# A change to a kernel

A Trainium2 kernel in raw Bass. Each change is traced through the code before it is run; then its result is given, and at the end why.

## The inputs

From the reference program:

~~~python
kernel_name = 'mk_xattn_ffn_d1_seqx_r8_42ee46'
~~~

The reference program's inputs, by name, type and shape:

~~~text
x: float32 [16, 100, 256]
ctx_2048: float32 [16, 1444, 256]
L0_xattn_Wq: float32 [256, 256]
L0_xattn_bq: float32 [256]
L0_xattn_Wkv: float32 [256, 512]
L0_xattn_bkv: float32 [512]
L0_xattn_Wp: float32 [256, 256]
L0_xattn_bp: float32 [256]
L0_ffn_Wr: float32 [256, 8]
L0_ffn_br: float32 [8]
L0_ffn_W1: float32 [256, 1024]
L0_ffn_b1: float32 [1024]
L0_ffn_W2: float32 [1024, 256]
L0_ffn_b2: float32 [256]
L0_ffn_A1: float32 [8, 16, 256]
L0_ffn_B1: float32 [8, 1024, 16]
L0_ffn_A2: float32 [8, 16, 1024]
L0_ffn_B2: float32 [8, 256, 16]
~~~

## The kernel

This version passes the check below. Parts that the changes do not touch are left out, as marked.

~~~python
from contextlib import ExitStack
import concourse.bass as bass
import numpy as np
from concourse import mybir
F32 = mybir.dt.float32
BF16 = mybir.dt.bfloat16
F16 = mybir.dt.float16
ALU = mybir.AluOpType
ACT = mybir.ActivationFunctionType
AX = mybir.AxisListType
RMAX = bass.bass_isa.ReduceOp.max
ds = bass.ds
P = 128
BATCH, SEQ, D = 16, 100, 256
H, HD = 16, 16
NQ = BATCH * SEQ
NK = 16 * 1444
E, R, FF = 8, 16, 1024
# ... lines 19 to 26 left out
INT_STEP = 2.0 ** -24
# ... lines 28 to 33 left out
K_STEPS = NK // STEP
# ... lines 35 to 37 left out
LOOP_N = (STEPS - 1 - RING - LOOP_AT) // RING
BODIES = 12
CHUNKS = 2 * BODIES
CSTEP = 962
CSIZE = NK - (CHUNKS - 1) * CSTEP
CHALF = CSIZE // 2
JOBS = 2 * QT_TILES
BLOCKS, BODY_C = 4, 3
QB = NQ // BLOCKS
GROUPS, GT = 15, 4
BTILES = GROUPS * GT
TILES = BODY_C * BTILES + 1
# ... lines 50 to 56 stand in the diff
REGIONS = [(0, REGION), (REGION, REGION), (2 * REGION, NK - 2 * REGION)]
KROWS = ((0, 0), (16, 0), (32, 0), (48, 1), (64, 1), (80, 2))
QROWS = ((0, 0), (16, 1), (32, 2), (48, 0), (64, 1), (80, 0))
NROW = 6 * HD
MROW = NROW + 3
SROWS = (0, 16, 32, 64, 80, 96)
HALVES = ((0, 48), (64, 112))
QS_PARTS = ((0, 7), (7, QT_TILES))
VCH = 20
VPARTS = GROUPS // 5
SLOTS_BLOCK = BODY_C * JOBS + 2
SLOTS_HEAD = BLOCKS * SLOTS_BLOCK + 2
assert sum(JOBS_AT) == JOBS and CSIZE % 2 == 0 and DUP == 64
# ... lines 70 to 95 left out
def build(nc, x, ctx, Wq, bq, Wkv, bkv, Wp, bp, Wr, br, W1, b1, W2, b2, A1, B1, A2, B2, out):
    stack = ExitStack()
    with stack:
        def sem(name):
            return stack.enter_context(nc.semaphore(name))
        def dram(name, shape, dt):
            return nc.dram_tensor(name, shape, dt, kind="Internal").ap()
        def tensors(st):
            return lambda name, shape, dt: st.enter_context(nc.sbuf_tensor(name, shape, dt))
        kT_d = dram("kT_parts", (3, D, NK), BF16)
        qT_d = dram("qT_parts", (3, D, XTILES * P), BF16)
        qi_d = dram("q_int", (D, NQP), BF16)
        v32_d = dram("v_float", (TILES * P, D), F32)
        v_d = dram("v_int", (H * 9, P, VCH * HD), F16)
        vx_d = dram("v_int_last", (H, P, HD), F16)
        x_rows, ctx_rows = x.rearrange("b s d -> (b s) d"), ctx.rearrange("b s d -> (b s) d")
        psum = stack.enter_context(nc.psum_tensor("psum", [P, 8, 512], F32))
# ... lines 113 to 120 stand in the diff
        vinv = sb("vinv", [P, D], F32)
        vmax = sb("vmax", [P, D], F32)
        qint = sb("qint", [P, QT_TILES, D], BF16)
        qintT = sb("qintT", [P, DC, NQP], BF16)
        qstep = sb("qstep", [P, H, XTILES], F32)
        O = sb("O", [SEQ, BLOCKS * H + 1, BLOCKS, HD], F32)
        with ExitStack() as st:
            sb = tensors(st)
            src = sb("src", [P, RING, TPS, D], F32)
            srcT = sb("srcT", [P, RING, DC, STEP], F32)
            kv = sb("kv", [P, RING, TPS, 2 * D], F32)
            kq = sb("kq", [P, RING, TPS * H, HD], F32)
# ... lines 133 to 141 left out
            xn = sb("xn", [P, XTILES, D], F32)
            xsq = sb("xsq", [P, QT_TILES, D], F32)
            stat = sb("stat", [P, 3, QT_TILES], F32)
        with ExitStack() as st:
            sb = tensors(st)
            K3 = sb("K3", [P, 2, NK], BF16)
            QT = sb("QT", [P, 3, NQP], BF16)
            QS = sb("QS", [P, NQP], BF16)
            K1 = sb("K1", [P, 2, 512], BF16)
            mpart = sb("mpart", [P, QT_TILES, CHUNKS], F32)
            mx = sb("mx", [P, 3, QT_TILES], F32)
            m3 = sb("m3", [P, 3, QT_TILES], BF16)
# ... lines 154 to 161 stand in the diff
                y = sb("y", [P, YR, GT, QB], F32)
                yx = sb("yx", [P, QB], F32)
                xh = sb("xh", [P, YR, GT, QB], F16)
                xhx = sb("xhx", [P, QB], F16)
            with ExitStack() as st2:
                sb = tensors(st2)
                vin = sb("vin", [P, VCH, D], F32)
                vo = sb("vo", [P, H, VCH, HD], F16)
                vinx = sb("vinx", [P, D], F32)
                vox = sb("vox", [P, H, HD], F16)
        with ExitStack() as st:
            sb = tensors(st)
# ... lines 174 to 184 left out
            combS = sb("combS", [E, QB], F32)
            sel_e = sb("sel_e", [E, E, P], F32)
            combB = sb("combB", [P, E, QB], F32)
# ... lines 188 to 196 left out
            t1d = sb("t1d", [P, E, QB], F32)
            mix = sb("mix", [P, FC, QB], F32)
            t2s = sb("t2s", [P, 2, QB], F32)
            res = sb("res", [SEQ, BLOCKS, D], F32)
            iota_i = sb("iota_i", [SEQ, E], mybir.dt.int32)
            with ExitStack() as st2:
# ... lines 203 to 205 left out
                oT = sb("oT", [P, DC, QB], F32)
# ... lines 207 to 210 left out
            with ExitStack() as st2:
                sb = tensors(st2)
                act_a = sb("act_a", [P, AR, QB], F32)
                act_c = sb("act_c", [P, CR, QB], F32)
        pool_passed, sp_passed, pe_passed = sem("pool_passed"), sem("sp_passed"), sem("pe_passed")
        weights_in, x_in, ident_ready, zeroed = sem("weights_in"), sem("x_in"), sem("ident_ready"), sem("zeroed")
# ... lines 217 to 237 left out
        main_init, ones_ready, ring_init = sem("main_init"), sem("ones_ready"), sem("ring_init")
        s1_ready, s1_free = sem("s1_ready"), sem("s1_free")
        m_step, m3_ready, mt_copied = sem("m_step"), sem("m3_ready"), sem("mt_copied")
        s2_ready, exp_done = sem("s2_ready"), sem("exp_done")
        summed, summed_x = sem("summed"), sem("summed_x")
        rounded_y, rounded_yx = sem("rounded_y"), sem("rounded_yx")
        table_ready = sem("table_ready")
        pv_done, pv_done_x = sem("pv_done"), sem("pv_done_x")
        evicted, rsum_done = sem("evicted"), sem("rsum_done")
# ... lines 247 to 254 left out
        p_ready, a_ready, c_made, mixed = sem("p_ready"), sem("a_ready"), sem("c_made"), sem("mixed")
        t2_done_c, t2_copied, rows_ready, block_done = sem("t2_done_c"), sem("t2_copied"), sem("rows_ready"), sem("block_done")
        def wait_prep_stores(eng):
            for r in range(RING):
                last = Step(STEPS - 1 - (STEPS - 1 - r) % RING)
                eng.wait_ge(k_stored[r], 48 * last.uses(r))
                eng.wait_ge(v_stored[r], 16 * last.uses(Q_STEPS + (r - Q_STEPS) % RING))
        def kv_psum(j):
            return psum[:, 2 + j, :]
        ct_psum, kt_psum = psum[:, 0:2, :], psum[:, 6:8, :]
        def qi_psum(c):
            return psum[:, 2 * c:2 * c + 2, :].rearrange("p a n -> p (a n)").bitcast(BF16)
# ... lines 267 to 274 stand in the diff
            return BODY_C * GROUPS * block_of(h, b) + GROUPS * c
        def tiles_before(h, b, c):
            return TILES * block_of(h, b) + 1 + BTILES * c
        def body_of(h, b, c):
            return BODIES * h + BODY_C * b + c
        PRO_SLOTS = BODIES * JOBS + 2
        def s1_at(h, b, c, pass1):
            if pass1:
                return PRO_SLOTS + SLOTS_HEAD * h + SLOTS_BLOCK * b + JOBS * c
            return PRO_SLOTS + SLOTS_HEAD * (H - 1) + 2 * b
        def bodies(eng, body, head_start=lambda h, pass1: None):
            with eng.Fori(0, H - 1) as h:
                head_start(h, True)
                with eng.Fori(0, BLOCKS) as b:
                    body(h, b, 0, True)
                    with eng.Fori(1, BODY_C) as c:
                        body(h, b, c, True, later=True)
                body(h, None, None, True)
            head_start(H - 1, False)
            with eng.Fori(0, BLOCKS) as b:
                body(H - 1, b, 0, False)
                with eng.Fori(1, BODY_C) as c:
                    body(H - 1, b, c, False, later=True)
        FW = 16 * (10 + E + E * DC)
        T2 = psum[:, 4:6, 0:QB]
# ... lines 300 to 302 left out
        def pool_after(pool):
            pool.wait_ge(s1_free, 2 + s1_at(H - 1, BLOCKS, 0, False) + 2)
            pool.memset(b2n[:], 0.0).then_inc(b2n_zero, 1)
            pool.iota(iota_i[:], pattern=[[1, E]], base=0, channel_multiplier=0).then_inc(f_const, 1)
# ... lines 307 to 309 left out
            pool.affine_select(out=sel_e[:], in_=sel_e[:], compare_op=ALU.not_equal, fill=1.0, base=0,
                               pattern=[[-1, E], [0, P]], channel_multiplier=1).then_inc(f_const, 1)
            seen = 2
            for step, value in ((0, 1.0), (1, -1.0)):
                for r in range(R):
                    m = mask_d[:, step:E]
                    pool.affine_select(out=m, in_=m, compare_op=ALU.not_equal, fill=value, base=-r,
                                       pattern=[[-R, E - step]], channel_multiplier=1).then_inc(f_zero, 1)
                    seen += 1
                    pool.wait_ge(f_zero, seen)
            pool.sem_inc(f_const, 1)
            with pool.Fori(0, BLOCKS) as b:
                for i in range(ITEMS):
                    f, e, _ = item(i)
                    pool.wait_ge(c_made, AR + ITEMS * b + i + 1)
                    if e == 0:
                        if i < 2:
                            pool.wait_ge(block_done, b)
                        pool.sem_inc(pool_passed, 1)
# ... lines 329 to 333 left out
        def act_after(act):
            act.wait_ge(w_turned, 1)
            act.activation(a1T[:], psum[:, 0, 0:D].rearrange("p (c n) -> p c n", c=DC), ACT.Copy).then_inc(w_ready, 1)
            act.wait_ge(w_turned, 2)
            act.activation(b1T[:].rearrange("p (c n) -> p c n", c=2), psum[:, 1:3, :], ACT.Copy, scale=LORA_SCALE)\
                .then_inc(w_ready, 1)
            for b in range(BLOCKS):
                act.wait_ge(o_turned, b + 1)
                act.wait_ge(o_proj, b)
                act.activation(oT[:], psum[:, 6:8, 0:QB], ACT.Copy).then_inc(oT_ready, 1)
            act.wait_ge(ln2_step, 7)
            act.activation(st2n[:, 2, :], st2n[:, 1, :], ACT.Sqrt).then_inc(ln2_root, 1)
            for b in range(BLOCKS):
                act.wait_ge(h_turned, b + 1)
                act.activation(hT[:, :, b * QB:(b + 1) * QB], psum[:, 6:8, 0:QB], ACT.Copy).then_inc(hT_ready, 1)
            act.wait_ge(r_step, 3)
            act.activation(lg[:, 1, :, :], lg[:, 0, :, :], ACT.Exp).then_inc(r_exp, 1)
            act.wait_ge(comb_turned, 1)
            act.activation(combT[:].rearrange("p (b n) -> p b n", b=BLOCKS), psum[0:E, 0:4, 0:QB], ACT.Copy)\
                .then_inc(combT_ready, 1)
            with act.Fori(0, BLOCKS) as b:
                for e in range(E):
# ... lines 356 to 358 left out
                    act.activation(combB[:, e, :], psum[:, e % 4, 0:QB], ACT.Copy).then_inc(combB_ready, 1)
                for i in range(ITEMS):
# ... lines 361 to 363 left out
                    act.activation(act_a[:, i % AR, :], psum[:, bank, 0:QB], ACT.Gelu_apprx_tanh, bias=b1c[:, f:f + 1])\
# ... lines 365 to 367 left out
                act.activation(t2s[:], T2, ACT.Copy).then_inc(t2_copied, 1)
        def dve_after(dve):
# ... lines 370 to 372 left out
            for hh in range(H):
                last = dve.tensor_tensor(attn[:, :, hh * HD:(hh + 1) * HD], rows[:, :, hh, :],
                                         vscale[0:SEQ, hh * HD:(hh + 1) * HD].unsqueeze(1).to_broadcast([SEQ, BATCH, HD]),
# ... lines 376 to 381 left out
            dve.tensor_copy(a2T[:].rearrange("p (a c) n -> p a (c n)", a=2), psum[:, 3:5, :]).then_inc(w_ready, 1)
            dve.wait_ge(w_turned, 4)
            dve.tensor_scalar(b2x[:].rearrange("p a n -> p (a n)"), psum[:, 5, :], LORA_SCALE, None, ALU.mult)\
                .then_inc(w_ready, 1)
            for b in range(BLOCKS):
                dve.wait_ge(o_proj, b + 1)
                at = 2 * (b % 2)
                dve.tensor_tensor(x1[:, BLOCKS * b:BLOCKS * (b + 1), :], psum[0:SEQ, at:at + 2, :].rearrange("p a (s n) -> p (a s) n", n=D),
# ... lines 390 to 420 left out
            then(dve.tensor_tensor(lg[:, 0, :, :], psum[0:SEQ, 4, 0:BATCH * E].rearrange("p (t e) -> p t e", e=E),
# ... lines 422 to 445 left out
            with dve.Fori(0, BLOCKS) as b:
                dve.wait_ge(combT_ready, 1)
                dve.tensor_copy(combS[:], combT[:, ds(b * QB, QB)]).then_inc(combS_ready, 1)
                dve.wait_ge(t1_ready, b + 1)
                for e in range(E):
                    last = dve.tensor_scalar(t1d[:, e, :], psum[:, 6, 0:QB], mask_d[:, e:e + 1], None, ALU.mult)
# ... lines 452 to 464 left out
                dve.tensor_tensor(res[:], psum[0:SEQ, 6:8, :].rearrange("p a (s n) -> p (a s) n", n=D),
                                  x1[:, ds(BLOCKS * b, BLOCKS), :], ALU.add).then_inc(block_done, 1)
        def pe_after(pe):
            pe.wait_ge(fw_in, FW)
            pe.wait_ge(s1_free, 2 + s1_at(H - 1, BLOCKS, 0, False) + 2)
            for c in range(DC):
                last = pe.transpose(psum[:, 0, c * P:(c + 1) * P], a1[:, c * P:(c + 1) * P], identf[:])
            last.then_inc(w_turned, 1)
            for c in range(FC):
                last = pe.transpose(psum[:, 1 + c // 4, c % 4 * P:(c % 4 + 1) * P], b1n[:, c, :, :].rearrange("p e r -> p (e r)"), identf[:])
            last.then_inc(w_turned, 1)
            for c in range(FC):
                last = pe.transpose(psum[:, 3 + c // 4, c % 4 * P:(c % 4 + 1) * P], a2[:, c * P:(c + 1) * P], identf[:])
            last.then_inc(w_turned, 1)
            for half in range(2):
                for c in range(DC):
                    last = pe.transpose(psum[:, 5, (half * DC + c) * P:(half * DC + c + 1) * P],
# ... lines 482 to 484 left out
            for b in range(BLOCKS):
                if b >= 1:
                    pe.wait_ge(oT_ready, b)
                for c in range(DC):
                    for s in range(BLOCKS):
                        last = pe.transpose(psum[:, 6 + c, s * SEQ:(s + 1) * SEQ], attn[:, BLOCKS * b + s, c * P:(c + 1) * P],
# ... lines 491 to 497 left out
                for s in range(BLOCKS):
                    for c in range(DC):
                        last = pe.matmul(psum[0:SEQ, 2 * (b % 2) + s // 2, s % 2 * D:(s % 2 + 1) * D],
                                         oT[:, c, s * SEQ:(s + 1) * SEQ], wp[:, c, :], start=(c == 0), stop=(c == DC - 1),
                                         skip_group_check=True)
                last.then_inc(o_proj, 1)
            pe.wait_ge(ln2_step, 9)
            for b in range(BLOCKS):
                if b >= 1:
                    pe.wait_ge(hT_ready, b)
                for c in range(DC):
                    for s in range(BLOCKS):
                        last = pe.transpose(psum[:, 6 + c, s * SEQ:(s + 1) * SEQ], attn[:, BLOCKS * b + s, c * P:(c + 1) * P],
                                            identf[0:SEQ, 0:SEQ])
                last.then_inc(h_turned, 1)
            for t in range(BATCH):
                pe.wait_ge(hT_ready, t // BLOCKS + 1)
                for c in range(DC):
                    last = pe.matmul(psum[0:SEQ, 4, t * E:(t + 1) * E], hT[:, c, t * SEQ:(t + 1) * SEQ], wr[:, c, :],
                                     start=(c == 0), stop=(c == DC - 1), skip_group_check=True)
# ... lines 518 to 520 left out
            for t in range(BATCH):
                last = pe.transpose(psum[0:E, t // 4, t % 4 * SEQ:(t % 4 + 1) * SEQ], lg[:, 3, t, :], identf[0:SEQ, 0:SEQ])
            last.then_inc(comb_turned, 1)
            pe.wait_ge(combT_ready, 1)
            pe.sem_inc(c_made, AR)
            pe.sem_inc(mixed, CR)
            pe.sem_inc(t2_done_c, CR // BATCH_I)
            def t2_batch(b, k):
# ... lines 529 to 531 left out
                for f2 in range(2):
                    for g in range(4):
                        i = BATCH_I * k + 2 * g + f2
                        f, e, _ = item(i)
                        last = pe.matmul(psum[32 * g:32 * g + R, 4 + e // 4, 0:QB], a2T[:, f, e * R:(e + 1) * R],
                                         act_c[:, i % CR, :], start=(f == 0), stop=(f == FC - 1), skip_group_check=True)
                last.then_inc(t2_done_c, 1)
            with pe.Fori(0, BLOCKS) as b:
                pe.wait_ge(block_done, b)
                for c in range(DC):
                    last = pe.matmul(psum[:, 6, 0:QB], a1T[:, c, :], hT[:, c, ds(b * QB, QB)], start=(c == 0), stop=(c == DC - 1))
                last.then_inc(t1_ready, 1)
                pe.wait_ge(combS_ready, b + 1)
                for e in range(E):
                    if e >= 4:
                        pe.wait_ge(combB_ready, E * b + e - 3)
                    pe.matmul(psum[:, e % 4, 0:QB], sel_e[:, e, :], combS[:], start=True, stop=True)\
# ... lines 549 to 551 left out
                for k in range(ITEMS // BATCH_I):
                    for i in range(BATCH_I * k, BATCH_I * (k + 1)):
                        f, e, bank = item(i)
                        if e == 0:
                            if i >= 4 * E:
                                pe.wait_ge(a_ready, ITEMS * b + i - 4 * E + 2 * E)
                            for c in range(DC):
                                pe.matmul(psum[:, bank, 0:QB], w1[:, c, f * P:(f + 1) * P], hT[:, c, ds(b * QB, QB)],
                                          start=(c == 0), stop=False, skip_group_check=True)
                        else:
                            pe.wait_ge(a_ready, ITEMS * b + i - 1)
                        pe.matmul(psum[:, bank, 0:QB], b1T[:, f * P:(f + 1) * P], t1d[:, e, :], start=False, stop=True,
                                  skip_group_check=True).then_inc(p_ready, 1)
# ... lines 565 to 569 left out
                for s in range(BLOCKS):
                    at = psum[0:SEQ, 6 + s // 2, s % 2 * D:(s % 2 + 1) * D]
                    cols = slice(s * SEQ, (s + 1) * SEQ)
                    for f in range(FC):
                        pe.matmul(at, mix[:, f, cols], w2[:, f, :], start=(f == 0), stop=False, skip_group_check=True)
                    for half in range(2):
                        pe.matmul(at, t2s[:, half, cols], b2x[:, half, :], start=False, stop=False, skip_group_check=True)
                    last = pe.matmul(at, combS[:, cols], b2_r[:], start=False, stop=True, skip_group_check=True)
# ... lines 578 to 580 left out
        def _(sp):
# ... lines 582 to 588 left out
            def key_row(k):
                if k.i is None and k.first == STEPS - 1:
                    return NK - STEP
                return (k.n - Q_STEPS) * STEP
            def load(k):
# ... lines 594 to 597 left out
                sp.dma_start(src[:, k.r, :, :], ctx_rows[ds(key_row(k), STEP), :].rearrange("(t p) d -> p t d", p=P))\
                    .then_inc(src_in[k.r], 16)
            def store_v(k):
# ... lines 601 to 606 left out
                else:
                    sp.dma_start(v32_d[ds(key_row(k), STEP), :].rearrange("(t p) d -> p t d", p=P),
                                 kv[:, k.r, :, D:2 * D]).then_inc(v_stored[k.r], 16)
            def store_k(k):
                if not has(k):
                    return
                for i, made in enumerate((part0, part1, part2)):
                    sp.wait_ge(made, k.n + 1)
                    sp.sem_inc(sp_passed, 1)
# ... lines 616 to 618 left out
                    elif k.i is None and k.first == STEPS - 1:
                        new = STEP - NK % STEP
                        dst = kT_d[i, :, NK - STEP + new:NK]
                    else:
                        dst = kT_d[i, :, ds(key_row(k), STEP)]
# ... lines 624 to 636 left out
            def load_region(head, parity, r):
                at, size = REGIONS[r]
                for row, i in KROWS:
                    sp.dma_start(K3[row:row + HD, parity, at:at + size],
                                 kT_d[i, ds(head * HD, HD), at:at + size]).then_inc(k_in[r], 16)
            def load_q(head, ring):
                for row, i in QROWS:
                    sp.dma_start(QT[row:row + HD, ring, :], qT_d[i, ds(head * HD, HD), 0:NQP]).then_inc(q_in, 16)
            def load_qs(head, piece):
                first, end = QS_PARTS[piece]
                for row in SROWS:
                    sp.dma_start(QS[row:row + HD, first * P:end * P], qi_d[ds(head * HD, HD), first * P:end * P])\
                        .then_inc(qs_in[piece], 16)
            def load_k1(head, cp, j):
                for k, (top, end) in enumerate(HALVES):
                    keys = ds((2 * cp + j) * CSTEP + k * CHALF, CHALF)
                    sp.dma_start(K1[top:end, j, 0:CHALF], kT_d[:, ds(head * HD, HD), keys]).then_inc(k1_in[j], 16)
# ... lines 654 to 667 left out
            with sp.Fori(0, 9) as c:
                sp.wait_ge(vo_ready, c)
                sp.dma_start(vin[:], v32_d[ds(c * VCH * P, VCH * P), :].rearrange("(t p) d -> p t d", p=P))\
# ... lines 671 to 676 left out
                sp.dma_start(v_d.rearrange("(h c) p n -> c p h n", c=9)[ds(c, 1), :, :, :].rearrange("c p h n -> (c p) h n"),
# ... lines 678 to 693 left out
            for q in range(VPARTS):
                sp.dma_start(vwin[:, q, :, :].rearrange("p t d -> p (t d)"), v_d[q, :, :]).then_inc(v_in[q], 16)
            sp.dma_start(vxw[:], vx_d[0, :, :]).then_inc(vxw_in, 16)
            def next_values(h, b, c, last, head_end):
                carry = 0 if last else (BODY_C * b + c + 1) // BODIES
                base = s1_at(h, b, c, True) + 2
                nxt = BODY_C * b + c + 1
                head = h + 1 + nxt // BODIES
                for q in range(VPARTS):
                    if not last and q == 0:
                        after_job(base + QT_TILES - 1)
                        load_k1(head % H, nxt % BODIES, 0)
                    if not last and q == 1 and head_end:
                        after_job(base + QT_TILES + QS_PARTS[0][1] - 1)
                        load_qs((h + 2) % H, 0)
                    if not last and q == 2:
                        after_job(base + JOBS - 1)
# ... lines 711 to 713 left out
                    sp.wait_ge(pv_done, YR + groups_before(h, b, c) + 5 * (q + 1))
                    sp.dma_start(vwin[:, q, :, :].rearrange("p t d -> p (t d)"),
                                 v_d[ds((h + carry) * 9 + 3 * ((c + 1) % BODY_C) + q, 1), :, :]
                                 .rearrange("a p n -> (a p) n")).then_inc(v_in[q], 16)
            def blocks(h, b, last, refill):
                head = (h if last else h + (b + 1) // BLOCKS)
                for c in range(BODY_C):
                    next_values(h, b, c, last, refill and c == BODY_C - 1)
                    if c == 0:
                        sp.wait_ge(pv_done_x, block_of(h, b) + 1)
                        sp.dma_start(vxw[:], vx_d[ds(head, 1), :, :].rearrange("a p n -> (a p) n"))\
# ... lines 725 to 752 left out
            sp.wait_ge(b2n_zero, 1)
            for e in range(E):
                sp.dma_start(b1n[:, :, e, :], B1[e].rearrange("(c p) r -> p c r", p=P)).then_inc(fw_in, 16)
            for e in range(E):
                for c in range(DC):
                    sp.dma_start(b2n[:, c, e // 4, e % 4, 0:R], B2[e, c * P:(c + 1) * P, :]).then_inc(fw_in, 16)
            with sp.Fori(0, BLOCKS) as b:
                sp.wait_ge(block_done, b + 1)
                sp.dma_start(out.rearrange("b s d -> s b d")[:, ds(BLOCKS * b, BLOCKS), :], res[:]).then_inc(out_stored, 16)
            sp.wait_ge(out_stored, 16 * BLOCKS)
        @block.gpsimd
        def _(pool):
# ... lines 765 to 786 stand in the diff
                    pool.wait_ge(inv_done, k.n + 1)
                    if k.i is not None or k.first >= RING:
                        pool.wait_ge(k_turned, k.n - RING + 1)
                    view = kv[:, k.r, :, 0:D].rearrange("p t (h d) -> p t h d", h=H)
                    out3 = kq[:, k.r, :, :].rearrange("p (t h) d -> p t h d", t=TPS)
                    for t in range(TPS):
                        last = pool.tensor_tensor(
                            out3[:, t, :, :], view[:, t, :, :],
                            kinv[:, k.r, t * H:(t + 1) * H].unsqueeze(2).to_broadcast([P, H, HD]), ALU.mult)
                    last.then_inc(scaled, 1)
                    pool.wait_ge(rounded_k, k.n + 1)
                    if k.i is None and k.first < Q_STEPS:
                        pool.wait_ge(qi_kept, k.first + 1)
                    pool.tensor_tensor(kq[:, k.r, :, :], kq[:, k.r, :, :],
                                       kscale[:, k.r, :].unsqueeze(2).to_broadcast([P, TPS * H, HD]), ALU.mult)\
# ... lines 802 to 822 left out
            pool.memset(vox[0:DUP, :, :], 0.0).then_inc(vx_zero, 1)
            two_ones = float(np.array([0x3F803F80], np.uint32).view(np.float32)[0])
            for parity in range(2):
                pool.memset(K3[NROW:MROW, parity, :].bitcast(F32), two_ones).then_inc(ones_ready, 1)
            pool.wait_ge(vx_stored, 16)
            pool.wait_ge(vo_stored, 16 * 9)
            pool.wait_ge(ones_ready, 2)
            pool.memset(y[:, YR - LAG_SUM:YR, :, :], 1.0).then_inc(ring_init, 1)
            pool.memset(xh[:, YR - LAG_PV:YR, :, :], 0.0).then_inc(ring_init, 1)
            pool.wait_ge(ring_init, 2)
            def body(h, b, c, pass1, later=False):
# ... lines 834 to 845 stand in the diff
                        .then_inc(rounded_y, 1)
            bodies(pool, body)
            pool_after(pool)
        @block.scalar
        def _(act):
            act.wait_ge(ln_step, 6)
            act.activation(stat[:, 2, :], stat[:, 1, :], ACT.Sqrt).then_inc(ln_root, 1)
            act.wait_ge(weights_in, 64)
            act.mul(wq[:], wq[:], HD ** -0.5).then_inc(wq_scaled, 1)
            act.mul(bq_r[:], bq_r[:], HD ** -0.5).then_inc(wq_scaled, 1)
            def slot(k):
                j = k + 1
                if has(j):
# ... lines 859 to 861 left out
                    act.activation(srcT[:, j.r, :, :], ct_psum, ACT.Copy).then_inc(src_copied, 1)
                j = k + -1
                if has(j):
# ... lines 865 to 868 left out
                    act.activation(part[0][:, j.r, :, :], kt_psum, ACT.Copy).then_inc(part0, 1)
                    act.wait_ge(rest0, j.n + 1)
                    act.activation(part[1][:, j.r, :, :], rest[:, j.r, :, :], ACT.Copy).then_inc(part1, 1)
            prep_slots(act, slot)
            act.wait_ge(qi_turned, 1)
            for c in range(DC):
                act.activation(qintT[:, c, :], qi_psum(c)[:, 0:NQP], ACT.Copy).then_inc(qi_copied, 1)
            def mt_copy(head, at):
                act.wait_ge(s1_ready, at + 2)
                act.wait_ge(m_in, 16 * head)
                act.activation(mT[:], psum[0:3 * QT_TILES, 0, :].bitcast(BF16)[:, 0:P], ACT.Copy)\
                    .then_inc(mt_copied, 1)
                act.wait_ge(mt_copied, head + 1)
                act.sem_inc(s1_free, 2)
                act.dma_start(QT[NROW:MROW, head % 3, :].rearrange("r (t c) -> r t c", c=P), mT[:]).then_inc(m_in, 16)
# ... lines 884 to 892 stand in the diff
                    mt_copy(h + 1, s1_at(h, BLOCKS, 0, True))
                    return
                if not later:
# ... lines 896 to 926 stand in the diff
            dve.tensor_scalar(stat[:, 1, :], stat[:, 0, :], 1.0 / D, None, ALU.mult).then_inc(ln_step, 1)
            dve.wait_ge(ln_step, 2)
            dve.tensor_tensor(xq, xq, stat[:, 1, :].unsqueeze(2).to_broadcast([P, QT_TILES, D]), ALU.subtract)\
                .then_inc(ln_step, 1)
            dve.wait_ge(ln_step, 3)
            dve.tensor_tensor(xsq[:], xq, xq, ALU.mult).then_inc(ln_step, 1)
            dve.wait_ge(ln_step, 4)
            dve.tensor_reduce(stat[:, 0, :], xsq[:], AX.X, ALU.add).then_inc(ln_step, 1)
            dve.wait_ge(ln_step, 5)
            dve.tensor_scalar(stat[:, 1, :], stat[:, 0, :], 1.0 / D, EPS, ALU.mult, ALU.add).then_inc(ln_step, 1)
            dve.wait_ge(ln_root, 1)
# ... lines 938 to 983 left out
                    if query:
                        dve.tensor_scalar(qstep[:, :, TPS * k.first:TPS * (k.first + 1)],
                                          kscale[:, k.r, :].rearrange("p (t h) -> p h t", t=TPS), -1.0, None, ALU.mult)\
                            .then_inc(qs_kept, 1)
                        n = min(TPS, QT_TILES - TPS * k.first)
                        dve.wait_ge(rounded_k, k.n + 1)
                        dve.tensor_copy(qint[:, TPS * k.first:TPS * k.first + n, :].rearrange("p t d -> p (t d)"),
                                        kq[:, k.r, 0:n * H, :].rearrange("p h d -> p (h d)")).then_inc(qi_kept, 1)
            prep_slots(dve, slot)
            dve.wait_ge(v_absmax, 1)
            dve.tensor_scalar(vscale[:], vabs[:], 1.0 / QMAX, SMIN, ALU.mult, ALU.max).then_inc(v_scaled, 1)
# ... lines 995 to 1002 stand in the diff
                dve.tensor_reduce(mpart[:, t, ds(2 * cp + j, 1)], s1_buf(n)[:, :, 0:CHALF], AX.XY, ALU.max)\
                    .then_inc(s1_free, 1)
            def maxima(head, at):
                dve.wait_ge(s1_free, 2 + at)
                steps = 6 * head
                dve.tensor_reduce(mx[:, 0, :], mpart[:], AX.X, ALU.max).then_inc(m_step, 1)
                dve.wait_ge(m_step, steps + 1)
                dve.tensor_tensor(mx[:, 2, :], mx[:, 0, :],
                                  qstep[:, ds(head, 1), 0:QT_TILES].rearrange("p a t -> p (a t)"), ALU.mult).then_inc(m_step, 1)
                dve.wait_ge(m_step, steps + 2)
                dve.tensor_scalar(mx[:, 1, :], mx[:, 2, :], float(np.log(PMAX)), None, ALU.add).then_inc(m_step, 1)
# ... lines 1014 to 1036 left out
            def outputs(B, at, n):
                dve.wait_ge(s1_ready, at + n + 2)
                view = s1_buf(n)[0:SEQ, 0, 0:32 * BLOCKS].rearrange("p (s k) -> p s k", k=32)
                dve.reciprocal(rsum[:], view[:, :, HD]).then_inc(rsum_done, 1)
                dve.wait_ge(rsum_done, B + 1)
                dve.tensor_tensor(O[:, ds(B, 1), :, :].rearrange("p a s d -> p (a s) d"), view[:, :, 0:HD],
                                  rsum[:].unsqueeze(2).to_broadcast([SEQ, BLOCKS, HD]), ALU.mult).then_inc(s1_free, 2)
            def body(h, b, c, pass1, later=False):
# ... lines 1045 to 1048 left out
                if later:
                    at = at + 2
                n = done = 0
                for s in range(GROUPS):
                    if pass1:
                        for _ in range(JOBS_AT[s]):
                            job(BODY_C * b + c, done % QT_TILES, done // QT_TILES, at, n)
                            n += 1
                            done += 1
                    if not later and s == EPI_SLOT:
                        outputs(block_of(h, b), at, n)
                        n += 2
            dve.wait_ge(ring_init, 2)
            bodies(dve, body)
            outputs(BLOCKS * H, s1_at(H - 1, BLOCKS, 0, False), 0)
            dve_after(dve)
# ... lines 1065 to 1071 stand in the diff
            def slot(k):
                j = k + 1
                if has(j):
                    query = j.i is None and j.first < Q_STEPS
                    if not query:
                        pe.wait_ge(src_in[j.r], 16 * j.uses(Q_STEPS + (j.r - Q_STEPS) % RING))
                    if j.i is not None or j.first >= 1:
                        pe.wait_ge(src_copied, j.n)
                    for c in range(DC):
                        for t in range(TPS):
                            rows = xn[:, TPS * j.first + t, c * P:(c + 1) * P] if query else src[:, j.r, t, c * P:(c + 1) * P]
                            last = pe.transpose(ct_psum[:, c, t * P:(t + 1) * P], rows, identf[:])
# ... lines 1084 to 1114 left out
            def job(head, cp, t, j, at, n, first=False):
                if t == 0:
                    pe.wait_ge(k1_in[j], 32 * (BODIES * head + cp + 1))
                for piece in range(2):
                    if first and j == 0 and t == QS_PARTS[piece][0]:
                        pe.wait_ge(qs_in[piece], 96 * (head + 1))
                pe.wait_ge(s1_free, at + n + 1)
                for k in range(2):
                    top, end = HALVES[k]
                    last = pe.matmul(s1_buf(n)[:, k, 0:CHALF], QS[top:end, t * P:(t + 1) * P], K1[top:end, j, 0:CHALF],
                                     start=True, stop=True)
                last.then_inc(s1_ready, 1)
            def maxima(head, at):
                pe.wait_ge(m3_ready, head + 1)
# ... lines 1129 to 1140 stand in the diff
            with pe.Fori(0, BODIES) as cp:
                for n in range(JOBS):
                    job(0, cp, n % QT_TILES, n // QT_TILES, JOBS * cp, n, first=True)
            maxima(0, PRO_SLOTS - 2)
            pe.wait_ge(ones_ready, 2)
# ... lines 1146 to 1174 stand in the diff
                    maxima(h + 1, s1_at(h, BLOCKS, 0, True))
                    return
                at = s1_at(h, b, c, pass1)
                if later:
                    at = at + 2
                T = tiles_before(h, b, c)
                queries = QT[0:MROW, h % 3, ds(b * QB, QB)]
                done = extra = 0
                def score_tile(s, j):
# ... lines 1184 to 1190 stand in the diff
                    for _ in range(count if pass1 else 0):
                        job(h + 1, BODY_C * b + c, done % QT_TILES, done // QT_TILES, at, done + extra, not later)
# ... lines 1193 to 1229 stand in the diff
            def head_start(h, pass1):
                pe.wait_ge(m_in, 16 * (h + 1))
                pe.wait_ge(q_in, 96 * (h + 1))
                for r in range(3):
# ... lines 1234 to 1244 stand in the diff
        'L0_ffn_Wr', 'L0_ffn_br', 'L0_ffn_W1', 'L0_ffn_b1', 'L0_ffn_W2', 'L0_ffn_b2', 'L0_ffn_A1', 'L0_ffn_B1',
        'L0_ffn_A2', 'L0_ffn_B2']
_OUTS = [((16, 100, 256), 'float32')]
def kernel(**inputs):
    import numpy as _np
    import concourse.bacc as _bacc
    from concourse import mybir as _mybir
    from concourse.bass_utils import run_bass_kernel_spmd as _run
    nc = _bacc.Bacc("TRN2", target_bir_lowering=False, num_devices=1)
    arrays, args = {}, []
    for name in _INS:
        a = _np.ascontiguousarray(inputs[name])
# ... lines 1257 to 1265 left out
~~~

## The check

Each version is built for the chip and then run in the instruction-level simulator with its race detector on. The run must end, and the outputs must be finite and agree with the reference within bounds. A version can fail by a data race, a semaphore race, a deadlock, NaN or inf, wrong values, a read of memory that it has not written, or a refusal by the build. The simulator fills memory that was never written with NaN and refuses most reads of bytes that still belong to an earlier tile. The race detector takes semaphore waits and drains, with what follows from them, as order. Queue order serves between TensorE's matmuls and transposes, except in the row-tile case below; on another engine it does not order a compute instruction's write after an earlier compute instruction's read, whatever the distance. It also counts as data races, when nothing orders them, two engines on one PSUM bank and 32-partition quadrant, reads included; two matmuls from different row tiles of one tiling mode into one bank and quadrant; and two Pool instructions in which different Q7 cores both read or both write the same 16 partitions, the cores being counted from each operand's start partition. A wait on an engine's compute instruction covers its earlier compute instructions. Most reads of SBUF or PSUM bytes last written under another tensor's name are refused, padding included.

## Change 1, to the kernel above

~~~diff
--- before.py
+++ after.py
@@ -50,7 +50,8 @@
 LASTK = NK - P
 DUP = BODY_C * BTILES * P - LASTK
 YR = 5
-LAG_SUM, LAG_PV = 2, 3
+LAG_SUM, LAG_PV = 1, 2
+S2_RING = 3
 SINGLE = (2, 6, 10, 14)
 JOBS_AT = [1 if s in SINGLE else 2 for s in range(GROUPS)]
 REGION = BTILES * P
@@ -113,8 +114,8 @@
         sb = tensors(stack)
         identf = sb("identf", [P, P], F32)
         identb = sb("identb", [P, P], BF16)
-        ones = sb("ones", [P, 1], F32)
-        ones_x = sb("ones_x", [P, 1], F32)
+        ones = sb("ones", [P, HD + 1], F32)
+        ones_x = sb("ones_x", [P, HD + 1], F32)
         sel = sb("sel", [P, HD + 1], F32)
         vabs = sb("vabs", [P, D], F32)
         vscale = sb("vscale", [P, D], F32)
@@ -154,8 +155,7 @@
             mT = sb("mT", [3 * QT_TILES, P], BF16)
             vwin = sb("vwin", [P, VPARTS, VCH, HD], F16)
             vxw = sb("vxw", [P, HD], F16)
-            pv_s = sb("pv_s", [P, QB], F32)
-            sum_s = sb("sum_s", [P, QB], F32)
+            acc_s = sb("acc_s", [P, QB], F32)
             rsum = sb("rsum", [SEQ, BLOCKS], F32)
             with ExitStack() as st2:
                 sb = tensors(st2)
@@ -267,8 +267,8 @@
         def s1_buf(n):
             return psum[:, 2 * (n % 2):2 * (n % 2) + 2, :]
         def s2_bank(j):
-            return psum[:, 4 + j % 2, 0:QB]
-        PV, SUM = psum[:, 6, 0:QB], psum[:, 7, 0:QB]
+            return psum[:, 4 + j % S2_RING, 0:QB]
+        ACC = psum[:, 7, 0:QB]
         def block_of(h, b):
             return BLOCKS * h + b
         def groups_before(h, b, c):
@@ -765,22 +765,20 @@
             pool.memset(identf[:], 0.0).then_inc(zeroed, 1)
             pool.memset(identb[:], 0.0).then_inc(zeroed, 1)
             pool.memset(sel[:], 0.0).then_inc(zeroed, 1)
-            pool.memset(ones[:], INT_STEP).then_inc(zeroed, 1)
-            pool.memset(ones_x[:], INT_STEP).then_inc(zeroed, 1)
+            for w in (ones, ones_x):
+                pool.memset(w[:, 0:HD], 0.0).then_inc(zeroed, 1)
+                pool.memset(w[:, HD:HD + 1], INT_STEP).then_inc(zeroed, 1)
             pool.memset(xn[:, QT_TILES:XTILES, :], 0.0).then_inc(zeroed, 1)
-            pool.wait_ge(zeroed, 6)
+            pool.wait_ge(zeroed, 8)
             pool.memset(xn[NQ % P:P, QT_TILES - 1, :], 0.0).then_inc(zeroed, 1)
-            pool.wait_ge(zeroed, 7)
+            pool.wait_ge(zeroed, 9)
             diag = dict(compare_op=ALU.not_equal, fill=1.0, base=0, pattern=[[-1, P]], channel_multiplier=1)
             pool.affine_select(out=identf[:], in_=identf[:], **diag).then_inc(ident_ready, 1)
             pool.affine_select(out=identb[:], in_=identb[:], **diag).then_inc(ident_ready, 1)
             for g in range(4):
-                pool.affine_select(out=sel[:, 0:HD], in_=sel[:, 0:HD], compare_op=ALU.not_equal, fill=1.0,
-                                   base=-32 * g, pattern=[[-1, HD]], channel_multiplier=1).then_inc(zeroed, 1)
-                pool.wait_ge(zeroed, 8 + 2 * g)
-                pool.affine_select(out=sel[:, HD:HD + 1], in_=sel[:, HD:HD + 1], compare_op=ALU.not_equal, fill=1.0,
-                                   base=-32 * g, pattern=[[-1, 1]], channel_multiplier=1).then_inc(zeroed, 1)
-                pool.wait_ge(zeroed, 9 + 2 * g)
+                pool.affine_select(out=sel[:], in_=sel[:], compare_op=ALU.not_equal, fill=1.0,
+                                   base=-32 * g, pattern=[[-1, HD + 1]], channel_multiplier=1).then_inc(zeroed, 1)
+                pool.wait_ge(zeroed, 10 + g)
             pool.memset(ones_x[0:DUP, :], 0.0).then_inc(ident_ready, 1)
             def slot(k):
                 if has(k):
@@ -834,12 +832,12 @@
                 if b is None:
                     return
                 if not later:
-                    pool.wait_ge(exp_done, 2 + tiles_before(h, b, 0))
+                    pool.wait_ge(exp_done, S2_RING + tiles_before(h, b, 0))
                     pool.wait_ge(pv_done_x, block_of(h, b))
                     pool.sem_inc(pool_passed, 1)
                     pool.tensor_scalar(xhx[:], yx[:], INT_STEP, 0.0, ALU.mult, ALU.add).then_inc(rounded_yx, 1)
                 for g in range(GROUPS):
-                    pool.wait_ge(exp_done, 2 + tiles_before(h, b, c) + GT * (g + 1))
+                    pool.wait_ge(exp_done, S2_RING + tiles_before(h, b, c) + GT * (g + 1))
                     pool.wait_ge(pv_done, groups_before(h, b, c) + g + 1)
                     pool.sem_inc(pool_passed, 1)
                     pool.tensor_scalar(xh[:, g % YR, :, :], y[:, g % YR, :, :], INT_STEP, 0.0, ALU.mult, ALU.add)\
@@ -884,9 +882,9 @@
             mt_copy(0, PRO_SLOTS - 2)
             act.wait_ge(vx_stored, 16)
             act.wait_ge(vo_stored, 16 * 9)
-            act.wait_ge(main_init, 2)
+            act.wait_ge(main_init, 1)
             act.wait_ge(ring_init, 2)
-            act.activation(yx[:, 0:1], ones[:], ACT.Exp).then_inc(table_ready, 1)
+            act.activation(yx[:, 0:1], ones[:, 0:1], ACT.Exp).then_inc(table_ready, 1)
             act.wait_ge(table_ready, 1)
             def body(h, b, c, pass1, later=False):
                 if b is None:
@@ -896,31 +894,28 @@
                     act.wait_ge(s2_ready, tiles_before(h, b, 0))
                     act.wait_ge(summed_x, block_of(h, b))
                     act.wait_ge(rounded_yx, block_of(h, b))
-                    act.activation(yx[:], s2_bank(1), ACT.Exp).then_inc(exp_done, 1)
+                    act.activation(yx[:], s2_bank(S2_RING - 1), ACT.Exp).then_inc(exp_done, 1)
                 for s in range(GROUPS):
-                    if not later and s == LAG_SUM:
+                    if not later and s == LAG_PV:
                         act.wait_ge(summed, YR + groups_before(h, b, 0))
+                        act.wait_ge(pv_done, YR + groups_before(h, b, 0))
                         act.wait_ge(rsum_done, block_of(h, b))
-                        act.activation(sum_s[:], SUM, ACT.Copy).then_inc(evicted, 1)
-                    if not later and s == LAG_PV:
-                        act.wait_ge(pv_done, YR + groups_before(h, b, 0))
-                        act.activation(pv_s[:], PV, ACT.Copy).then_inc(evicted, 1)
+                        act.activation(acc_s[:], ACC, ACT.Copy).then_inc(evicted, 1)
                     act.wait_ge(summed, groups_before(h, b, c) + s + 1)
                     act.wait_ge(rounded_y, groups_before(h, b, c) + s + 1)
                     for j in range(GT):
                         act.wait_ge(s2_ready, tiles_before(h, b, c) + GT * s + j + 1)
-                        act.activation(y[:, s % YR, j, :], s2_bank(j), ACT.Exp).then_inc(exp_done, 1)
+                        act.activation(y[:, s % YR, j, :], s2_bank(GT * s + j), ACT.Exp).then_inc(exp_done, 1)
             bodies(act, body)
             act.wait_ge(summed, YR + groups_before(H, 0, 0))
+            act.wait_ge(pv_done, YR + groups_before(H, 0, 0))
             act.wait_ge(rsum_done, BLOCKS * H)
-            act.activation(sum_s[:], SUM, ACT.Copy).then_inc(evicted, 1)
-            act.wait_ge(pv_done, YR + groups_before(H, 0, 0))
-            act.activation(pv_s[:], PV, ACT.Copy).then_inc(evicted, 1)
+            act.activation(acc_s[:], ACC, ACT.Copy).then_inc(evicted, 1)
             act_after(act)
         @block.vector
         def _(dve):
             dve.wait_ge(x_in, 32)
-            dve.wait_ge(zeroed, 7)
+            dve.wait_ge(zeroed, 9)
             xq = xn[:, 0:QT_TILES, :]
             dve.tensor_reduce(stat[:, 0, :], xq, AX.X, ALU.add).then_inc(ln_step, 1)
             dve.wait_ge(ln_step, 1)
@@ -995,8 +990,7 @@
             dve.wait_ge(v_scaled, 1)
             dve.reciprocal(vinv[:], vscale[:]).then_inc(v_scaled, 1)
             dve.wait_ge(k_turned, STEPS)
-            dve.memset(PV, 0.0).then_inc(main_init, 1)
-            dve.memset(SUM, 1.0).then_inc(main_init, 1)
+            dve.memset(ACC, 1.0).then_inc(main_init, 1)
             wait_prep_stores(dve)
             def job(cp, t, j, at, n):
                 dve.wait_ge(s1_ready, at + n + 1)
@@ -1065,7 +1059,7 @@
         @block.tensor
         def _(pe):
             pe.wait_ge(ident_ready, 3)
-            pe.wait_ge(zeroed, 7)
+            pe.wait_ge(zeroed, 9)
             pe.wait_ge(xn_ready, 2)
             pe.wait_ge(weights_in, 64)
             pe.wait_ge(wq_scaled, 2)
@@ -1129,12 +1123,12 @@
                 pe.wait_ge(s1_free, at + 2)
                 pe.transpose(psum[0:3 * QT_TILES, 0, :].bitcast(BF16)[:, 0:P], m3[:].rearrange("p a t -> p (a t)"),
                              identb[:]).then_inc(s1_ready, 2)
-            pe.wait_ge(main_init, 2)
+            pe.wait_ge(main_init, 1)
             pe.wait_ge(src_copied, STEPS)
             pe.wait_ge(biased, TPS * STEPS)
             pe.wait_ge(rest0, STEPS)
             pe.sem_inc(s1_free, 2)
-            pe.sem_inc(exp_done, 2)
+            pe.sem_inc(exp_done, S2_RING)
             pe.sem_inc(summed, YR - LAG_SUM)
             pe.sem_inc(rounded_y, YR)
             pe.sem_inc(pv_done, YR - LAG_PV)
@@ -1146,29 +1140,27 @@
             pe.wait_ge(ring_init, 2)
             pe.wait_ge(v_in[VPARTS - 1], 16)
             def turn_out(B, at, n):
-                pe.wait_ge(evicted, 2 * (B + 1))
+                pe.wait_ge(evicted, B + 1)
                 pe.wait_ge(s1_free, at + n + 1)
                 for s in range(BLOCKS):
-                    pe.matmul(s1_buf(n)[0:SEQ, 0, 32 * s:32 * s + HD], pv_s[:, s * SEQ:(s + 1) * SEQ], sel[:, 0:HD],
-                              start=True, stop=True, skip_group_check=True)
-                    last = pe.matmul(s1_buf(n)[0:SEQ, 0, 32 * s + HD:32 * s + HD + 1], sum_s[:, s * SEQ:(s + 1) * SEQ],
-                                     sel[:, HD:HD + 1], start=True, stop=True, skip_group_check=True)
+                    last = pe.matmul(s1_buf(n)[0:SEQ, 0, 32 * s:32 * s + HD + 1], acc_s[:, s * SEQ:(s + 1) * SEQ], sel[:],
+                                     start=True, stop=True, skip_group_check=True)
                 last.then_inc(s1_ready, 2)
             def sum_group(T, g, start):
                 if g >= 0:
-                    pe.wait_ge(exp_done, 2 + T + GT * (g + 1))
+                    pe.wait_ge(exp_done, S2_RING + T + GT * (g + 1))
                 for j in range(GT):
-                    last = pe.matmul(SUM[32 * j:32 * j + 1, :], ones[:], y[:, g % YR, j, :],
+                    last = pe.matmul(ACC[32 * j:32 * j + HD + 1, :], ones[:], y[:, g % YR, j, :],
                                      start=(start and j > 0), stop=True, skip_group_check=True)
                 last.then_inc(summed, 1)
-            def value_group(before, g, start):
+            def value_group(before, g):
                 if g >= 0 and g % 5 == 0:
                     pe.wait_ge(v_in[g // 5], 16 * (before + 1))
                 pe.wait_ge(rounded_y, YR + g + 1 + GROUPS * before)
                 for j in range(GT):
-                    last = pe.matmul(PV[32 * j:32 * j + HD, :], vwin[:, g % GROUPS // 5, GT * (g % 5) + j, :],
+                    last = pe.matmul(ACC[32 * j:32 * j + HD, :], vwin[:, g % GROUPS // 5, GT * (g % 5) + j, :],
                                      xh[:, g % YR, j, :],
-                                     start=(start and j > 0), stop=True, skip_group_check=True)
+                                     start=False, stop=True, skip_group_check=True)
                 last.then_inc(pv_done, 1)
             def body(h, b, c, pass1, later=False):
                 if b is None:
@@ -1184,7 +1176,7 @@
                     if s < GROUPS:
                         t = GT * s + j
                         pe.wait_ge(exp_done, T + t + 1)
-                        pe.matmul(s2_bank(j), K3[0:MROW, h % 2, ds(c * REGION + t * P, P)], queries,
+                        pe.matmul(s2_bank(t), K3[0:MROW, h % 2, ds(c * REGION + t * P, P)], queries,
                                   start=True, stop=True).then_inc(s2_ready, 1)
                 def next_jobs(count):
                     nonlocal done
@@ -1193,37 +1185,32 @@
                         done += 1
                 for s in range(GROUPS):
                     if s == 0 and not later:
-                        pe.wait_ge(exp_done, T + 1)
-                        pe.matmul(s2_bank(1), K3[0:MROW, h % 2, LASTK:NK], queries, start=True, stop=True)\
+                        pe.wait_ge(exp_done, T + S2_RING - 1)
+                        pe.matmul(s2_bank(S2_RING - 1), K3[0:MROW, h % 2, LASTK:NK], queries, start=True, stop=True)\
                             .then_inc(s2_ready, 1)
                     score_tile(s, 0)
+                    score_tile(s, 1)
+                    next_jobs(JOBS_AT[s])
+                    score_tile(s, 2)
+                    score_tile(s, 3)
                     g = s - LAG_SUM
                     if not later and g == 1:
-                        pe.wait_ge(evicted, 2 * block_of(h, b) + 1)
-                        pe.wait_ge(exp_done, 2 + T)
-                        pe.matmul(SUM[0:1, :], ones_x[:], yx[:], start=True, stop=True, skip_group_check=True)\
+                        pe.wait_ge(evicted, block_of(h, b) + 1)
+                        pe.wait_ge(exp_done, S2_RING + T)
+                        pe.matmul(ACC[0:HD + 1, :], ones_x[:], yx[:], start=True, stop=True, skip_group_check=True)\
                             .then_inc(summed_x, 1)
                         sum_group(T, 0, True)
                     if later or g != 0:
                         sum_group(T, g, False)
-                    score_tile(s, 1)
-                    if s not in SINGLE:
-                        next_jobs(1)
-                    score_tile(s, 2)
-                    if s in SINGLE:
-                        next_jobs(1)
                     g = s - LAG_PV
                     if not later and g == 1:
-                        pe.wait_ge(evicted, 2 * block_of(h, b) + 2)
                         pe.wait_ge(vxw_in, 16 * (block_of(h, b) + 1))
                         pe.wait_ge(rounded_yx, block_of(h, b) + 1)
-                        pe.matmul(PV[0:HD, :], vxw[:], xhx[:], start=True, stop=True,
+                        pe.matmul(ACC[0:HD, :], vxw[:], xhx[:], start=False, stop=True,
                                   skip_group_check=True).then_inc(pv_done_x, 1)
-                        value_group(body_of(h, b, c), 0, True)
+                        value_group(body_of(h, b, c), 0)
                     if later or g != 0:
-                        value_group(body_of(h, b, c), g, False)
-                    score_tile(s, 3)
-                    next_jobs(JOBS_AT[s] - 1)
+                        value_group(body_of(h, b, c), g)
                     if not later and s == EPI_SLOT:
                         turn_out(block_of(h, b), at, done)
                         extra = 2
@@ -1234,11 +1221,11 @@
                     pe.wait_ge(k_in[r], 96 * (h + 1))
                 pe.sem_inc(pe_passed, 1)
             bodies(pe, body, head_start)
-            pe.wait_ge(exp_done, 2 + tiles_before(H, 0, 0) - 1)
+            pe.wait_ge(exp_done, S2_RING + tiles_before(H, 0, 0) - 1)
             for g in range(-LAG_SUM, 0):
                 sum_group(0, g, False)
             for g in range(-LAG_PV, 0):
-                value_group(body_of(H, 0, 0), g, False)
+                value_group(body_of(H, 0, 0), g)
             turn_out(BLOCKS * H, s1_at(H - 1, BLOCKS, 0, False), 0)
             pe_after(pe)
 _INS = ['x', 'ctx_2048', 'L0_xattn_Wq', 'L0_xattn_bq', 'L0_xattn_Wkv', 'L0_xattn_bkv', 'L0_xattn_Wp', 'L0_xattn_bp',
~~~

### Trace

1. The hunks, in order.
 - Constants: `LAG_SUM, LAG_PV = 1, 2` and `S2_RING = 3`.
 - `ones`, `ones_x` grow from 1 to 17 columns; `pv_s` and `sum_s` become `acc_s`.
 - PSUM: scores rotate over banks 4, 5, 6; `PV` (bank 6) and `SUM` (bank 7) become `ACC` (bank 7).
 - Pool init: `zeroed` targets become 8, 9 and 10+g; `sel` is filled by one select per g.
 - Pool body: offset 2 on `exp_done` becomes `S2_RING`.
 - ACT: `main_init` 1, bank `GT * s + j`, one eviction per block.
 - DVE: one memset of `ACC`.
 - PE: seeds, `turn_out`, sum and value groups on `ACC`, slot order, tail.

2. `zeroed` counts. The memsets give identf 1, identb 2, sel 3, ones 5, ones_x 7, xn 8, so `wait_ge(zeroed, 8)` is exact. The xn tail makes 9, and selects start only after 9. Each select adds one: 10, 11, 12, 13, matching `10 + g`. DVE's and PE's 9 can be met only by the xn tail. PE's `ident_ready` 3 includes the `ones_x[0:DUP, :]` memset, issued after 13, so `sel` and both weights precede PE's reads. The two memsets per weight touch disjoint columns on the same partitions, hence the same cores.

3. `sel`: the predicate `p - 32g - i` is zero at row 32g+i, i from 0 to 16. Row 32g+16 selects the sum into column 16. `DUP == 64`, so the lower half of `ones_x` is zero in all 17 columns.

4. Does the score ring reuse a bank too early? The extra tile has index T-1 and bank 4+2; tile t has index T+t and bank 4+t%3. A body has 60 tiles and 60%3 = 0, so bodies join evenly. At a block end tile 59 uses bank 6 and the next extra also uses bank 6. The extra waits `exp_done >= T + S2_RING - 1`, that is 3 + (T-1): all earlier exps, tile 59 included. In block 0, T = 1 and the seed 3 meets 3. Tile 0 waits T+1, that is T-2 exps; bank 4's last user, tile 57, has index T-4. Tile 2 waits T+3, so the extra has been read. Tile 3 waits T+4, so tile 0 has been read. ACT's `s2_bank(GT * s + j)` names the same bank as PE's `s2_bank(t)`.

5. Is bank 6 free of preparation accesses at the first score? `kt_psum` covers banks 6 and 7. PE waits `main_init` 1, from a DVE memset after DVE's preparation slots, and `rest0` STEPS. The printed ACT loop increments `part0` after its read of `kt_psum` and waits `rest0` before making `part1`. The DVE lines making `rest0` are left out, so whether they wait on `part0` is not visible. The same wait protected the bank-6 memset previously, and that memset is replaced by PE accesses behind the DVE memset of bank 7. Both banks are halves of the same two-bank ACT read, so the remaining memset needs the same order as the new score does.

6. Flags in `ACC`. At s=2 of a block's first body, `ACC[0:HD + 1, :]` gets `start=True`, clearing quadrant 0. `sum_group(T, 0, True)` starts quadrants 1 to 3 and accumulates in quadrant 0. All rows 32j to 32j+16 are now written: zeros in the first 16, the sum in the 17th. Group 1 of sums adds. The first value matmul is at s=3, every one with `start=False`, and adds onto those zeros. The Trainium skill's PSUM page says a matmul without `first_mm` adds where the bit is set, and that `first_mm` clears one bank per quadrant; no later start occurs in the block. The sum rows are outside each value output's 16 rows.

7. Do old and new blocks mix? With s=0 the sum g=-1 and value g=-2 finish old groups; at s=1 the sum for g=0 is skipped and value g=-1 finishes. At s=2 value g=0 is skipped. The first new write waits `evicted >= block_of + 1`. ACT evicts at s == 2 after `summed` 5+G and `pv_done` 5+G. For G=0: 4 + 1 = 5 and 3 + 2 = 5. Thus the ACT read and PE writes of bank 7 are ordered both ways.

8. Is there a cycle at s=2? PE scores tiles 8 to 11 before waiting for `evicted`. Tile 11 needs the exp of tile 8, which ACT issues after its eviction. That eviction needs only PE slots 0 and 1, plus `rsum_done` B, which belongs to the previous block's output. Tiles 8 to 10 need exps through 7, issued before eviction. PE then needs exps through tile 7 for sum group 1. No cycle arises.

9. Rings of y and xh. ACT at slot s waits `summed >= G + s + 1`. With seed 4 and first group -1, s-3 completions cover through s-5, the previous user of `y[:, s % YR]`. `rounded_y` has seed 5, so s-4 rounds also cover s-5. Pool for g waits `pv_done >= G + g + 1`; seed 3 with first group -2 covers g-5. At a middle slot 7, sum g=6 uses slot 1 and value g=5 uses slot 0, while exp 7 uses slot 2. PE's value wait `YR + g + 1` is the round of g.

10. First-trip contents: g=-1 reads y[4], filled by `YR - LAG_SUM:YR` = 4:5. Values read xh[3] and xh[4], filled by 3:5, and vwin part 2, covered by `v_in[VPARTS - 1]`. `ACC` is 1.0 on all 128 partitions, so rows 17 to 31 of each quadrant copied into `acc_s` are finite and meet zeros in `sel`. The dummy sum is positive, whether the bits add or overwrite, so its reciprocal is finite and goes to O slot 0.

11. `turn_out`: `acc_s` supplies 128 rows and `sel` 17 columns; output columns 32s to 32s+16 are those `outputs` reads. Reuse of `acc_s` is held by `rsum_done`, downstream of the matmuls. `EPI_SLOT` is left out; PE's wait and ACT's early eviction permit slot 3 or later, and the lag moved earlier rather than later. Job counts before it match DVE: both complete `JOBS_AT[s]` jobs first, giving equal `at + n`.

12. Operand legality: M=17 outputs start at 0, 32, 64, 96 and end by 113, each within a 32-column tile; contraction is 128 rows, so there is no second row tile in the bank. ACT's table warm-up now reads column 0 of `ones`, which is 0.0, giving a finite exp.

13. Value loads: part q reload waits `pv_done` YR + G + 5(q+1), which with seed 3 plus the two leading groups is completion of group 5q+4. Value groups run a slot earlier, so SP is released earlier too.

14. Tail: `S2_RING + tiles_before(H, 0, 0) - 1` is the seed plus every tile. One sum and two value groups remain, reaching ACT's YR offsets; the last PE `turn_out` waits `evicted` 65, and 64 in-loop plus one give it. The main phase's own SBUF tensors shrink by 1600 bytes; tensors after `acc_s` move by that much against preparation tensors. Printed starts wait `vx_stored`, `vo_stored` and `wait_prep_stores`; the vin and vox loading lines are partly left out.

15. No fault follows from the printed lines. The riskiest access is the reuse of bank 6 by tile 59 and the next extra, closed by `pe.wait_ge(exp_done, T + S2_RING - 1)`; next is the shared accumulator, closed by the single set of starts at s=2. The forecast is a pass, with residual doubt over the shifted aliases and unseen waits.

Verdict before the run: it passes the check (chance of passing: 84 in 100).

### Result

The version passed the check. It also gave the right result on a Trainium2 chip.

## Why change 1 passed

A near version failed with a data race:

~~~text
RaceCondition: Single-core race (core 0)
READ(y) without proper synchronization with prior op WRITE(y) which is Activation instruction #11836, but this READ is only synchronized with Activation instructions through #11835.
Prior Instruction I-4086 : ACT Activation wait:S[s2_ready]>=R[Activation_tmp_4083] out=[dt.float32@y_set+7600:[[8000, 128], [1, 400]]] in=[dt.float32@psum_set+3072:[[4096, 128], [1, 400]], 0, 1, 0] func=ActivationFunctionType.Exp  update:S[exp_done]++1
[cut]
~~~

From that version to this one:

~~~diff
--- before.py
+++ after.py
@@ -1222,5 +1222,5 @@
                 pe.sem_inc(pe_passed, 1)
             bodies(pe, body, head_start)
-            pe.wait_ge(exp_done, 2 + tiles_before(H, 0, 0) - 1)
+            pe.wait_ge(exp_done, S2_RING + tiles_before(H, 0, 0) - 1)
             for g in range(-LAG_SUM, 0):
                 sum_group(0, g, False)
~~~

`exp_done` now starts from the seed `S2_RING` = 3, so each threshold counting completed exps must carry 3. The tail is the easiest place to miss. With `TILES` = 181 and 64 blocks, `tiles_before(H, 0, 0) - 1` is 11584, the number of exps. The kept line waits for 3 + 11584 = 11587, reached only after the last exp.

The near version waits for 11586, met after 11583 exps. The message names the missing one: the ACT write at `y_set+7600`. Since 7600 = 4·1600 + 3·400, it is slot 4, tile 3 of `y`; `psum_set+3072` is bank 6, where tile 59 belongs. The read is likely the last matmul of `sum_group(0, -1, False)`, which takes `y[:, 4, 3, :]`. `sum_group` waits only `if g >= 0`, and tile 59's score waited only for tile 56's exp, so the tail wait alone orders this read. "only synchronized with Activation instructions through #11835" against "#11836" is exactly the one missing exp.

Between bodies the same unguarded group is covered by the score waits on `exp_done`. The deciding rule comes from the message and the code's counts: a semaphore wait must reach past the write.

The trace in hindsight. The forecast was right. Step 14 decided it: "S2_RING + tiles_before(H, 0, 0) - 1" is "the seed plus every tile", 3 + 11584 = 11587. The trace did not say that this wait alone guards the tail's `y` read, and ranked bank 6 first; that reuse also closes, in step 4. Steps 5, 11 and 14 rested partly on left-out lines: the making of `rest0`, `EPI_SLOT`, and the loads around `vin` and `vox`. The simulator pass settles those three doubts for the checker; the chip run gave the right result.

To carry over. When a ring's depth changes the starting value of a completion semaphore, recount every threshold on it, the wait after the loop included, and look hardest where a helper skips its own wait for negative group numbers.
